# A change to a kernel

A Trainium2 kernel in raw Bass for eight cores. Each change is traced through the code before it is run; then its result is given, and at the end why.

## The inputs

From the reference program:

~~~python
kernel_name = 'mk_seq_preln_d1_jaxref_1024_80472a'
def setup_inputs(seed: int = 0):
    np.random.seed(seed)
    _w = jnp.asarray
    def _L0_attn_setup():
        import jax, jax.numpy as jnp
        import numpy as np
        B, S, D, H, DH, FF = (4, 4096, 1024, 16, 64, 4096)
        EPS = 1e-06
        def _layer_norm(x, g, b):
            m = jnp.mean(x, axis=-1, keepdims=True)
            v = jnp.mean(jnp.square(x - m), axis=-1, keepdims=True)
            return (x - m) * jax.lax.rsqrt(v + 1e-05) * g + b
        key = jax.random.key(seed)
        ks = jax.random.split(key, 8)
        s = 0.02
        return {'src': jax.random.normal(ks[0], (B, S, D), dtype=jnp.float32), 'Wq': jax.random.normal(ks[1], (D, H * DH), dtype=jnp.float32) * s, 'bq': jnp.zeros((H * DH,), jnp.float32), 'Wk': jax.random.normal(ks[2], (D, H * DH), dtype=jnp.float32) * s, 'bk': jnp.zeros((H * DH,), jnp.float32), 'Wv': jax.random.normal(ks[3], (D, H * DH), dtype=jnp.float32) * s, 'bv': jnp.zeros((H * DH,), jnp.float32), 'Wo': jax.random.normal(ks[4], (H * DH, D), dtype=jnp.float32) * s, 'bo': jnp.zeros((D,), jnp.float32), 'W1': jax.random.normal(ks[5], (D, FF), dtype=jnp.float32) * s, 'b1': jnp.zeros((FF,), jnp.float32), 'W2': jax.random.normal(ks[6], (FF, D), dtype=jnp.float32) * s, 'b2': jnp.zeros((D,), jnp.float32), 'g1': jnp.ones((D,), jnp.float32), 'be1': jnp.zeros((D,), jnp.float32), 'g2': jnp.ones((D,), jnp.float32), 'be2': jnp.zeros((D,), jnp.float32)}
    _L0_attn_in = _L0_attn_setup()
    def _L0_ffn_setup():
        import jax, jax.numpy as jnp
        import numpy as np
        R = 64
        key = jax.random.key(seed)
        k1, k2, k3 = jax.random.split(key, 3)
        B, S, D_IN, D_OUT = (8, 4096, 1024, 1024)
        x = jax.random.normal(k1, (B, S, D_IN), dtype=jnp.float32)
        weight = jax.random.normal(k2, (D_OUT, D_IN), dtype=jnp.float32) * (1.0 / np.sqrt(D_IN))
        disha = jax.random.normal(k3, (R, D_OUT), dtype=jnp.float32) * 0.01
        return {'x': x, 'weight': weight, 'disha': disha}
    _L0_ffn_in = _L0_ffn_setup()
    _d = {
        "L0_attn_src": _L0_attn_in["src"],
        "L0_attn_Wq": _L0_attn_in["Wq"],
        "L0_attn_bq": _L0_attn_in["bq"],
        "L0_attn_Wk": _L0_attn_in["Wk"],
        "L0_attn_bk": _L0_attn_in["bk"],
        "L0_attn_Wv": _L0_attn_in["Wv"],
        "L0_attn_bv": _L0_attn_in["bv"],
        "L0_attn_Wo": _L0_attn_in["Wo"],
        "L0_attn_bo": _L0_attn_in["bo"],
        "L0_attn_W1": _L0_attn_in["W1"],
        "L0_attn_b1": _L0_attn_in["b1"],
        "L0_attn_W2": _L0_attn_in["W2"],
        "L0_attn_b2": _L0_attn_in["b2"],
        "L0_attn_g1": _L0_attn_in["g1"],
        "L0_attn_be1": _L0_attn_in["be1"],
        "L0_attn_g2": _L0_attn_in["g2"],
        "L0_attn_be2": _L0_attn_in["be2"],
        "L0_ffn_weight": _L0_ffn_in["weight"],
        "L0_ffn_disha": _L0_ffn_in["disha"],
    }
    _x0 = _d["L0_attn_src"]
    _d["L0_attn_src"] = jax.random.normal(jax.random.fold_in(jax.random.key(seed), 1), (8, 4096, 1024), dtype=_x0.dtype)
    del _x0
    return _d
~~~

## The kernel

This version passes the check below. Parts that the changes do not touch are left out, as marked.

~~~python
import contextlib
import numpy as np
import ml_dtypes
import concourse.bass as bass
import concourse.mybir as mybir
from concourse.bass_utils import run_bass_kernel_spmd
F32 = mybir.dt.float32
BF16 = mybir.dt.bfloat16
U8 = mybir.dt.uint8
AF = mybir.ActivationFunctionType
ALU = mybir.AluOpType
S, D, P, T, H, DH, FF = 4096, 1024, 128, 32, 16, 64, 4096
NCH = D // P
NFCH = FF // P
NSUP = T // 2
NG = T // 4
HALF = 512
EPS_LN = 1e-5
EPS_Z = 1e-6
BF = np.dtype(ml_dtypes.bfloat16)
def build_nc():
# ... lines 22 to 33 left out
    b1_d = nc.dram_tensor("b1c", [P, NFCH], F32, kind="ExternalInput").ap()
# ... lines 35 to 41 left out
    idb_d = nc.dram_tensor("identb", [P, P], BF16, kind="ExternalInput").ap()
    one_d = nc.dram_tensor("onesb", [P, P], BF16, kind="ExternalInput").ap()
    out_d = nc.dram_tensor("out", [S, D], F32, kind="ExternalOutput").ap()
    qt_d = nc.dram_tensor("qt_s", [NSUP, P, 2, NCH, P], BF16, kind="Internal").ap()
# ... lines 46 to 48 left out
    with es:
# ... lines 50 to 53 left out
        def VB(off, n):
            return av[:, off:off + 2 * n].bitcast(BF16)
        def chunks(v):
            return v.rearrange("p (c s) -> p c s", c=NCH)
        w2_v = [VB(2048 * c, D) for c in range(NFCH)]
        REG = [65536 + 16384 * r for r in range(6)]
        w1_v = [chunks(VB(REG[j], NCH * D)) for j in range(4)]
        m_v = chunks(VB(REG[4], NCH * D))
        wf_v = chunks(VB(REG[5], NCH * D))
        wk_v = chunks(VB(REG[1], NCH * D))
        wv_v = chunks(VB(REG[4], NCH * D))
        wq_v = chunks(VB(REG[5], NCH * D))
        wo_v = chunks(VB(REG[2], NCH * D))
        W = 163840
        srcT = [chunks(VB(REG[3], NCH * 512)), chunks(VB(REG[3] + 8192, NCH * 512)),
                chunks(VB(W + 53248, NCH * 512))]
        xbuf = [VF(W, D), VF(W + 4096, D)]
        zf = VF(W + 8192, D)
        kacc = VF(W + 12288, D)
        xbst = VF(W + 16384, D)
        be2b = VF(W + 20480, D)
        kbf = [VB(W + 24576, D), VB(W + 26624, D)]
        vbf = [VB(W + 28672, D), VB(W + 30720, D)]
        srcbf = [VB(W + 32768, D), VB(W + 34816, D)]
        kahi, kalo = srcbf
        qst = [VB(W + 36864 + 4096 * h, 2 * D).rearrange("p (u c s) -> p u c s", u=4, c=4)
               for h in range(2)]
        zq = [VB(2048 * 31, 512), VB(2048 * 31 + 1024, 512)]
        bk1b = VF(W + 45056, D)
        eq = [VB(W + 49152, 512), VB(W + 50176, 512)]
        ebf, ebl = VB(W + 51200, D), VB(W + 20480, D)
        xe = [VF(2048 * (16 + 2 * k), D) for k in range(6)]
        kx = [VB(2048 * 28, D), VB(2048 * 29, D)]
        zf1, ebf1 = VF(2048 * 14, D), VB(2048 * 30, D)
        bkrow, onerow = VF(0, D)[0:1, :], VF(4096, P)[0:1, :]
        slot = [VF(W + 4096 * k, D) for k in range(6)]
        g1b, be1b = VF(W + 24576, D), VF(W + 28672, D)
        bob = VB(W + 57344, D)
        nb = VB(W + 34816, D)
        g2b = VF(W + 36864, D)
        dsh2 = g2b
        x1T = [chunks(VB(W + 45056, NCH * 256)), chunks(VB(W + 40960, NCH * 256))]
        hT = [VB(W + 49152 + 512 * k, 256) for k in range(3)]
        qs = VB(W + 51200, 2 * D).rearrange("p (u c s) -> p u c s", u=2, c=NCH)
        qs1 = VB(W + 20480, 2 * D).rearrange("p (u c s) -> p u c s", u=2, c=NCH)
        nT = chunks(VB(W + 55296, D))
        b2b = VB(W + 32768, D)
        ksb = VB(W + 59392, D).rearrange("p (c s) -> p c s", c=NCH)
# ... lines 102 to 108 stand in the diff
        b1c = VF(o + 512, NFCH)
        mrc = VF(o + 640, 2 * T).rearrange("p (k t) -> p k t", k=2)
        m0c, r0c = VF(o + 640, T), VF(o + 768, T)
        nm0c = VF(o + 896, T)
        bqc, bq1c = VF(o + 1024, NCH), VF(o + 1056, NCH)
        bvc, kscol = VF(o + 1088, NCH), VF(o + 1120, NCH)
        bnst = [VF(o + 1152 + 48 * k, 12).rearrange("p (k n) -> p k n", k=2) for k in range(6)]
        mvu = [VF(o + 1440 + 8 * k, 2) for k in range(2)]
        mvt = [VF(o + 1456 + 8 * k, 2) for k in range(2)]
        mvx = [VF(o + 1472 + 8 * k, 2) for k in range(2)]
        ru = [VF(o + 1488 + 4 * k, 1) for k in range(2)]
        rt = [VF(o + 1496 + 4 * k, 1) for k in range(2)]
        rx = [VF(o + 1504 + 4 * k, 1) for k in range(2)]
        ec, km1, kez, mhc = [VF(o + 1512 + 4 * k, 1) for k in range(4)]
        nc.const_aps.register(F32, EPS_LN, ec[:, 0:1])
        nc.const_aps.register(F32, -1.0, km1[:, 0:1])
        nc.const_aps.register(F32, EPS_Z, kez[:, 0:1])
        psY = es.enter_context(nc.psum_tensor("psY", [P, 2048], F32))
        psH = es.enter_context(nc.psum_tensor("psH", [P, 1024], F32))
        psS = es.enter_context(nc.psum_tensor("psS", [P, 1024], F32))
        psK, psV = psY[:, 0:1024], psY[:, 1024:2048]
        ybank = [psY[:, 512 * k:512 * (k + 1)] for k in range(4)]
# ... lines 131 to 139 left out
        s_id, s_const, s_rows = sema("id_in"), sema("const_in"), sema("rows_in")
# ... lines 141 to 152 left out
        s_out = [sema("out0"), sema("out1")]
# ... lines 154 to 157 left out
        a_src, a_tr, a_ev, a_k, a_v, a_z = (sema("a_src"), sema("a_tr"), sema("a_ev"),
                                            sema("a_k"), sema("a_v"), sema("a_z"))
        a_ke, a_kb, a_vb, a_kv, a_ks, a_xb = (sema("a_ke"), sema("a_kb"), sema("a_vb"),
# ... lines 161 to 169 left out
        b_h, b_g, b_y, b_yd = sema("b_h"), sema("b_g"), sema("b_y"), sema("b_yd")
        b_src, b_bo, b_at, b_t, b_bnt, b_mvt, b_rt = (sema("b_src"), sema("b_bo"), sema("b_at"),
                                                      sema("b_t"), sema("b_bnt"), sema("b_mvt"),
                                                      sema("b_rt"))
        b_gt, b_x1, b_x1b, b_b2, b_tx, b_xT = (sema("b_gt"), sema("b_x1"), sema("b_x1b"),
                                               sema("b_b2"), sema("b_tx"), sema("b_xT"))
        b_den, b_de, b_rc, b_qh = sema("b_den"), sema("b_de"), sema("b_rc"), sema("b_qh")
        b_u, b_bnu, b_mvu, b_ru, b_gu, b_xa = (sema("b_u"), sema("b_bnu"), sema("b_mvu"),
                                               sema("b_ru"), sema("b_gu"), sema("b_xa"))
        b_bnx, b_mvx, b_rx, b_n, b_tn, b_nT, b_wf, b_o = (
            sema("b_bnx"), sema("b_mvx"), sema("b_rx"), sema("b_n"), sema("b_tn"), sema("b_nT"),
            sema("b_wf"), sema("b_o"))
        e_cen, e_tn, e_nT, s_oe = sema("e_cen"), sema("e_tn"), sema("e_nT"), sema("oe_out")
        b_ws, b_et, b_eu, b_ex = sema("b_ws"), sema("b_et"), sema("b_eu"), sema("b_ex")
# ... lines 184 to 189 stand in the diff
                return VF(W + (55296, 34816)[k % 2], HALF)
            return slot[2 * (j % 3) + 1][:, HALF * (k % 2):HALF * (k % 2 + 1)]
        def qbuf(j):
            return qs1 if j == 1 else qs
        def k_bank(t):
            return [psK, psV, psH.ap(), psK][t] if t < 4 else psK
        def v_bank(t):
            return [psV, psH.ap(), psK, psV][t] if t < 4 else psV
        QL = NCH * NG - 10
        q_last = [sbank[0], ybank[2], ybank[3]]
# ... lines 200 to 215 left out
        def k_free(eng, t, done):
            if t >= 6:
                eng.wait_ge(done, t - 1)
            elif t >= 4:
# ... lines 220 to 228 left out
        def sync_a(sy):
            def x_load(t):
# ... lines 231 to 233 left out
                elif t >= 8:
# ... lines 235 to 281 left out
        def pool_a(gp):
            def k_sum(t):
# ... lines 284 to 286 left out
                else:
                    gp.wait_ge(a_ks, t)
                    gp.tensor_tensor(kacc[:, :], kacc[:, :], k_buf(t)[:, :],
                                     ALU.add).then_inc(a_ks, 1)
            def w2_load(c):
                gp.dma_start(w2_v[c][:, :], w2_d[c * P:(c + 1) * P, :]).then_inc(s_w2, 16)
            def w_load(t):
# ... lines 294 to 300 left out
                elif 16 <= t < 24:
# ... lines 302 to 304 left out
                elif 24 <= t < 29:
# ... lines 306 to 308 left out
            for w in range(NCH):
                gp.dma_start(wv_v[:, w, :], wv_d[w * P:(w + 1) * P, :]).then_inc(s_wv[w], 16)
# ... lines 311 to 322 left out
        def q_exp(sc, n):
# ... lines 324 to 327 left out
            sc.activation(eq[n % 2][:, :], q_bank(n), AF.Exp, bias=bqc[:, c:c + 1])
            sc.activation(zq[n % 2][:, :], q_bank(n), AF.Identity,
                          bias=bq1c[:, c:c + 1]).then_inc(a_qe, 1)
# ... lines 331 to 335 left out
        def act_a(sc):
            def rstd(t):
                sc.wait_ge(a_var, t + 1)
                sc.activation(r0c[:, t:t + 1], r0c[:, t:t + 1], AF.Ln, bias=EPS_LN).then_inc(a_ln, 1)
                sc.wait_ge(a_ln, t + 1)
                sc.activation(r0c[:, t:t + 1], r0c[:, t:t + 1], AF.Exp,
                              scale=-0.5).then_inc(a_rstd, 1)
            def k_exp(t):
# ... lines 344 to 346 left out
                elif t >= 2:
                    sc.wait_ge(a_kb, t - 1)
                sc.activation(e_buf(t)[:, :], z_buf(t)[:, :], AF.Exp, bias=-1.0).then_inc(a_ke, 1)
            def v_out(t):
                sc.wait_ge(a_v, t + 1)
                if t >= 2:
                    sc.wait_ge(a_kv, t - 1)
                sc.activation(vbf[t % 2][:, :], v_bank(t), AF.Copy).then_inc(a_vb, 1)
            def evac(t):
# ... lines 356 to 363 stand in the diff
            rstd(0)
            rstd(1)
            evac(0)
            evac(1)
            rstd(2)
            evac(2)
            rstd(3)
# ... lines 371 to 373 left out
            rstd(4)
# ... lines 375 to 377 left out
            rstd(5)
# ... lines 379 to 381 left out
            rstd(6)
            sc.wait_ge(a_mem, 6)
            for t in range(4, T):
                if 5 <= t < T - 2:
                    rstd(t + 2)
# ... lines 387 to 422 left out
        def dve_a(v):
            def stats(t):
                p = t % 2
                x_done(v, t)
                if t >= 2:
                    v.wait_ge(a_var, t - 1)
                v.bn_stats(bnst[p][:, 0, :], x_buf(t)[:, 0:512])
                v.bn_stats(bnst[p][:, 1, :], x_buf(t)[:, 512:1024]).then_inc(a_bn, 1)
                v.wait_ge(a_bn, t + 1)
                v.bn_aggr(mrc[:, :, t], bnst[p][:, :, :]).then_inc(a_var, 1)
            def norm(t):
                if t >= 8:
                    v.wait_ge(s_tr[t % 2], 16 * (t // 2 - 3))
                elif t >= 2:
# ... lines 437 to 440 left out
            def x_be2(t):
                if t == 0:
                    v.wait_ge(s_be2, 16)
                if t >= 9:
                    v.wait_ge(s_xbst, 16 * (t - 8))
                elif t < 8:
                    v.wait_ge(a_src, t + 1)
                v.tensor_tensor(xbst[:, :] if t >= 8 else x_buf(t)[:, :], x_buf(t)[:, :],
                                be2b[:, :], ALU.add).then_inc(a_xb, 1)
            def k_in(t):
                v.wait_ge(a_k, t + 1)
                if t >= 4:
                    v.wait_ge(a_kb, t)
                elif t >= 2:
                    v.wait_ge(a_kb, t - 1)
                elif t == 0:
                    v.wait_ge(a_mem, 6)
                v.tensor_tensor(z_buf(t)[:, :], k_bank(t), bk1b[:, :], ALU.add).then_inc(a_z, 1)
            def k_out(t):
                v.wait_ge(a_ke, t + 1)
                k_free(v, t, a_kv)
                k_free(v, t, a_ks)
                v.scalar_tensor_tensor(k_buf(t)[:, :], e_buf(t)[:, :], 1.0, z_buf(t)[:, :], ALU.min,
                                       ALU.max).then_inc(a_kb, 1)
            v.memset(onerow, 1.0).then_inc(a_one, 1)
            v.memset(ec[:, 0:1], EPS_LN).then_inc(a_mem, 1)
# ... lines 467 to 469 left out
            stats(0)
            norm(0)
            stats(1)
# ... lines 473 to 475 left out
            v.tensor_scalar(bk1b[:, :], psH[:, :], 1.0, None, ALU.add).then_inc(a_mem, 1)
            v.tensor_scalar(bq1c[:, :], bqc[:, :], 1.0, None, ALU.add).then_inc(a_mem, 1)
            stats(2)
            norm(2)
            stats(3)
            norm(3)
            k_in(0)
            k_in(1)
            k_out(0)
            k_in(2)
            k_out(1)
            k_in(3)
            stats(4)
            norm(4)
            k_out(2)
# ... lines 491 to 502 stand in the diff
                for n in q_slots(t)[0]:
                    q_out(v, n)
                if t == T - 2:
                    last_prep(v)
                if t + 3 < T:
                    stats(t + 3)
                if 6 <= t < T - 2:
# ... lines 510 to 518 stand in the diff
                te.wait_ge(a_vb, T)
            elif n >= QL + 3:
                te.wait_ge(a_qe, n - 2)
            elif n >= 2:
                te.wait_ge(a_qe, n - 1)
            elif n == 1:
                te.wait_ge(a_ev, 6)
            for w in range(NCH):
                ii = te.matmul(q_bank(n), wq_v[:, w, c * P:(c + 1) * P], srcT[g % 3][:, w, :],
                               start=(w == 0), stop=(w == NCH - 1))
            ii.then_inc(a_q, 1)
        def kv_sum(te, t):
            te.wait_ge(a_kb, t + 1)
            te.wait_ge(a_vb, t + 1)
            for c in range(NCH):
                ii = te.matmul(psH[:, c * P:(c + 1) * P], vbf[t % 2][:, c * P:(c + 1) * P],
                               k_buf(t)[:, c * P:(c + 1) * P],
                               start=(t == 0 and c in (0, 4)), stop=(t == T - 1 and c in (3, 7)))
            ii.then_inc(a_kv, 1)
        def pe_a(te):
            def src_tr(t):
# ... lines 540 to 542 left out
                else:
                    te.wait_ge(s_id, 16)
                for c in range(NCH):
                    ii = te.transpose(psT[:, c * P:(c + 1) * P],
                                      srcbf[t % 2][:, c * P:(c + 1) * P], identb[:, :])
                ii.then_inc(a_tr, 1)
            def proj(t, ps, wgt, done):
                lo = (t % 4) * P
                for w in range(NCH):
                    for nh in range(2):
                        ii = te.matmul(ps[:, nh * 512:(nh + 1) * 512],
                                       srcT[(t // 4) % 3][:, w, lo:lo + P],
                                       wgt[:, w, nh * 512:(nh + 1) * 512],
                                       start=(w == 0), stop=(w == NCH - 1))
                ii.then_inc(done, 1)
            def part(t, w, ps, wgt, done):
                for nh in range(2):
                    ii = te.matmul(ps[:, nh * 512:(nh + 1) * 512],
# ... lines 561 to 563 left out
                if w == NCH - 1:
                    ii.then_inc(done, 1)
            te.wait_ge(s_bk, 16)
            te.wait_ge(a_one, 1)
            for nh in range(2):
                ii = te.matmul(psH[:, nh * 512:(nh + 1) * 512], onerow,
                               bkrow[:, nh * 512:(nh + 1) * 512], start=True, stop=True)
            ii.then_inc(a_bk, 1)
# ... lines 572 to 596 left out
            proj(3, k_bank(3), wk_v, a_k)
            te.wait_ge(a_z, 3)
            for w in range(NCH):
                te.wait_ge(s_wv[w], 16)
                part(0, w, v_bank(0), wv_v, a_v)
                part(1, w, v_bank(1), wv_v, a_v)
                if w == 3:
                    te.wait_ge(a_z, 4)
                    for u in range(3):
                        part(2, u, v_bank(2), wv_v, a_v)
# ... lines 607 to 615 stand in the diff
            te.wait_ge(a_vb, 3)
            proj(4, psK, wk_v, a_k)
            kv_sum(te, 2)
            te.wait_ge(a_vb, 4)
            proj(4, psV, wv_v, a_v)
            kv_sum(te, 3)
            for t in range(5, T):
                if t >= 6:
# ... lines 624 to 627 left out
                proj(t, psK, wk_v, a_k)
# ... lines 629 to 632 left out
                te.wait_ge(a_vb, t)
                proj(t, psV, wv_v, a_v)
# ... lines 635 to 637 left out
        def x_in(sy, j, sub):
            sy.dma_start(home(j, sub)[:, :], x_d[(2 * j + sub) * P:(2 * j + sub + 1) * P, :]
                         ).then_inc(s_xs[sub], 16)
        def src_norm(sc, j, sub):
            t = 2 * j + sub
            sc.wait_ge(s_xs[sub], 16 * (j + 1))
            sc.activation(home(j, sub)[:, :], home(j, sub)[:, :], AF.Identity,
                          bias=nm0c[:, t:t + 1], scale=r0c[:, t:t + 1]).then_inc(b_src, 1)
        def bo_add(gp, j, sub):
            gp.wait_ge(b_src, 2 * j + sub + 1)
            gp.tensor_tensor(home(j, sub)[:, :], home(j, sub)[:, :], bob[:, :],
                             ALU.add).then_inc(b_bo, 1)
        def attn(te, j, sub, nh, bank):
            for c in range(NCH):
                ii = te.matmul(bank, qbuf(j)[:, sub, c, :],
                               m_v[:, c, nh * HALF:(nh + 1) * HALF], start=(c == 0),
                               stop=(c == NCH - 1))
            ii.then_inc(b_at, 1)
        def t_add(v, j, sub, nh, bank):
            half = home(j, sub)[:, nh * HALF:(nh + 1) * HALF]
            v.wait_ge(b_at, 4 * j + 2 * sub + nh + 1)
            v.wait_ge(b_bo, 2 * j + sub + 1)
            v.tensor_tensor(half, bank, half, ALU.add).then_inc(b_t, 1)
        def t_stats(v, j, sub):
            n = 2 * j + sub + 1
            v.wait_ge(b_t, 2 * n)
            v.bn_stats(bnst[sub][:, 0, :], home(j, sub)[:, 0:512])
            v.bn_stats(bnst[sub][:, 1, :], home(j, sub)[:, 512:1024]).then_inc(b_bnt, 1)
            v.wait_ge(b_bnt, n)
            v.bn_aggr(mvt[sub][:, :], bnst[sub][:, :, :]).then_inc(b_mvt, 1)
        def t_rstd(gp, j, sub):
            gp.wait_ge(b_mvt, 2 * j + sub + 1)
            gp.tensor_scalar(rt[sub][:, :], mvt[sub][:, 1:2], EPS_LN, None,
                             ALU.add).then_inc(b_et, 1)
            gp.wait_ge(b_et, 2 * j + sub + 1)
            gp.tensor_tensor(rt[sub][:, :], rt[sub][:, :], mhc[:, :], ALU.pow).then_inc(b_rt, 1)
        def x1(v, j, sub):
            n, hm = 2 * j + sub + 1, home(j, sub)
# ... lines 676 to 680 left out
            v.scalar_tensor_tensor(hm[:, :], hm[:, :], rt[sub][:, 0:1], be1b[:, :], ALU.mult,
                                   ALU.add).then_inc(b_x1, 1)
        def x1_cast(sc, j, sub):
            sc.wait_ge(b_x1, 2 * j + sub + 1)
# ... lines 685 to 689 left out
            elif 2 * j + sub >= 1:
# ... lines 691 to 693 left out
            sc.activation(nb[:, :], home(j, sub)[:, :], AF.Copy).then_inc(b_x1b, 1)
        def b2_add(gp, j, sub):
            gp.wait_ge(b_x1b, 2 * j + sub + 1)
            gp.wait_ge(b_x1, 2 * j + sub + 1)
            gp.tensor_tensor(home(j, sub)[:, :], home(j, sub)[:, :], b2b[:, :],
                             ALU.add).then_inc(b_b2, 1)
        def x1_turn(sy, j, sub):
            sy.wait_ge(b_x1b, 2 * j + sub + 1)
            sy.wait_ge(b_h, NFCH * (j - 1))
            sy.dma_start_transpose(x1T[j % 2][:, :, sub * P:(sub + 1) * P], nb[:, :]
                                   ).then_inc(s_tx[sub], 16)
        def n_turn(sy, j, sub):
            sy.wait_ge(b_n, 2 * j + sub + 1)
            if 4 * j + 2 * sub > 0:
                sy.wait_ge(b_wf, 4 * j + 2 * sub)
            sy.dma_start_transpose(nT[:, :, :], nb[:, :]).then_inc(s_tn[sub], 16)
        def x1_tr(te, j, sub, bank):
            te.wait_ge(b_x1b, 2 * j + sub + 1)
            for c in range(NCH):
                ii = te.transpose(bank[:, c * P:(c + 1) * P], nb[:, c * P:(c + 1) * P],
                                  identb[:, :])
            ii.then_inc(b_tx, 1)
# ... lines 716 to 723 left out
        def den(te, j, k, bank, done):
            for c in (2 * k, 2 * k + 1):
                lo = 256 * (c % 2)
                ii = te.matmul(bank[:, lo:lo + 256].rearrange("p (u s) -> p u s", u=2),
                               ksb[:, c, :], qbuf(j)[:, :, c, :], start=(c % 2 == 0),
                               stop=(c % 2 == 1))
            ii.then_inc(done, 1)
        def den_out(sc, j, k, bank):
# ... lines 732 to 734 left out
            elif j >= 3:
                sc.wait_ge(s_out[1], 16 * (j - 2))
            sc.activation(ring(j, k), bank, AF.Identity, bias=EPS_Z).then_inc(b_de, 1)
# ... lines 738 to 749 left out
        def u_add(v, j, k):
            half = home(j, k // 2)[:, (k % 2) * HALF:(k % 2 + 1) * HALF]
            v.wait_ge(b_yd, 4 * j + k + 1)
            v.wait_ge(b_b2, 2 * j + k // 2 + 1)
            v.tensor_tensor(half, ybank[k], half, ALU.add).then_inc(b_u, 1)
        def u_stats(v, j, sub):
            n = 2 * j + sub + 1
            v.wait_ge(b_u, 2 * n)
            v.bn_stats(bnst[2 + sub][:, 0, :], home(j, sub)[:, 0:512])
            v.bn_stats(bnst[2 + sub][:, 1, :], home(j, sub)[:, 512:1024]).then_inc(b_bnu, 1)
            v.wait_ge(b_bnu, n)
            v.bn_aggr(mvu[sub][:, :], bnst[2 + sub][:, :, :]).then_inc(b_mvu, 1)
        def u_rstd(gp, j, sub):
            gp.wait_ge(b_mvu, 2 * j + sub + 1)
            gp.tensor_scalar(ru[sub][:, :], mvu[sub][:, 1:2], EPS_LN, None,
                             ALU.add).then_inc(b_eu, 1)
            gp.wait_ge(b_eu, 2 * j + sub + 1)
            gp.tensor_tensor(ru[sub][:, :], ru[sub][:, :], mhc[:, :], ALU.pow).then_inc(b_ru, 1)
        def u_gain(v, j, sub):
# ... lines 769 to 771 left out
            v.wait_ge(b_mvu, 2 * j + sub + 1)
            v.scalar_tensor_tensor(hm[:, :], hm[:, :], mvu[sub][:, 0:1], g2b[:, :], ALU.subtract,
                                   ALU.mult).then_inc(b_gu, 1)
        def xa(v, j, sub):
            n, hm = 2 * j + sub + 1, home(j, sub)
            v.wait_ge(b_gu, n)
            v.wait_ge(b_ru, n)
            v.wait_ge(s_xb, 16 * n)
            v.scalar_tensor_tensor(hm[:, :], hm[:, :], ru[sub][:, 0:1], side(j)[:, :], ALU.mult,
                                   ALU.add).then_inc(b_xa, 1)
# ... lines 782 to 786 left out
        def x_rstd(gp, j, sub):
            gp.wait_ge(b_mvx, 2 * j + sub + 1)
            gp.tensor_scalar(rx[sub][:, :], mvx[sub][:, 1:2], EPS_LN, None,
                             ALU.add).then_inc(b_ex, 1)
# ... lines 791 to 803 left out
        def final(te, j, sub, nh, bank):
            te.wait_ge(s_tn[sub], 16 * (j + 1))
            for c in range(NCH):
                ii = te.matmul(bank, nT[:, c, :], wf_v[:, c, nh * HALF:(nh + 1) * HALF],
                               start=(c == 0), stop=(c == NCH - 1))
            ii.then_inc(b_wf, 1)
        def o_add(v, j, sub, nh, bank):
            half = home(j, sub)[:, nh * HALF:(nh + 1) * HALF]
            v.wait_ge(b_wf, 4 * j + 2 * sub + nh + 1)
            v.tensor_tensor(half, bank, half, ALU.add).then_inc(b_o, 1)
        def o_store(sy, j, sub):
            t = 2 * j + sub
            sy.wait_ge(b_o, 2 * t + 2)
            sy.dma_start(out_d[t * P:(t + 1) * P, :], home(j, sub)[:, :]).then_inc(s_out[sub], 16)
# ... lines 818 to 858 left out
        def pool_f(gp):
# ... lines 860 to 862 left out
            for c in (29, 30):
                gp.dma_start(w2_v[c][:, :], w2_d[c * P:(c + 1) * P, :]).then_inc(s_w2, 16)
# ... lines 865 to 884 left out
            gp.dma_start(w2_v[c][:, :], w2_d[c * P:(c + 1) * P, :]).then_inc(s_w2b, 16)
        def act_f(sc):
# ... lines 887 to 891 left out
            def z_inv(k):
# ... lines 893 to 895 left out
                sc.activation(zring[k % 2], sbank[1], AF.Ln, bias=EPS_Z).then_inc(f_ln, 1)
                sc.wait_ge(f_ln, k + 1)
                sc.activation(zring[k % 2], zring[k % 2], AF.Exp, scale=-1.0).then_inc(f_z, 1)
# ... lines 899 to 921 left out
        def dve_f(v):
            def m_out(j):
                c, nh = j // 2, j % 2
                v.wait_ge(f_m, j + 1)
                v.tensor_copy(m_v[:, c, nh * HALF:(nh + 1) * HALF], mbank[j % 4]).then_inc(f_md, 1)
# ... lines 927 to 940 left out
            for r in range(2):
                x, y = r * DH, (r + 1) * DH
                v.wait_ge(f_kv, r + 1)
                v.tensor_tensor(kzp[x:y, :, x:y], kvp[x:y, :, x:y], ztmp[x:y, :, x:y],
                                ALU.add).then_inc(f_kvz, 1)
# ... lines 946 to 989 left out
            v.scalar_tensor_tensor(nb[:, :], hm[:, :], rt[1][:, 0:1], be1b[:, :], ALU.mult,
                                   ALU.add).then_inc(b_x1b, 1)
# ... lines 992 to 994 left out
            v.tensor_copy(x1T[0][:, :, P:2 * P], chunks(hbf)).then_inc(b_xT, 1)
            q_out(v, QL + 9)
            v.scalar_tensor_tensor(hm[:, :], hm[:, :], rt[1][:, 0:1], be1b[:, :], ALU.mult,
                                   ALU.add).then_inc(b_x1, 1)
        def pe_f(te):
            def m_proj(j):
# ... lines 1001 to 1006 left out
                te.matmul(mbank[j % 4], kvz[:, c * P:(c + 1) * P],
                          wo_v[:, c, nh * HALF:(nh + 1) * HALF], start=True,
# ... lines 1009 to 1016 left out
            def attn_00(nh):
                for c in range(NCH):
# ... lines 1019 to 1023 left out
                    ii = te.matmul(mbank[nh], qs[:, 0, c, :], m_v[:, c, nh * HALF:(nh + 1) * HALF],
                                   start=(c == 0), stop=(c == NCH - 1))
                ii.then_inc(b_at, 1)
# ... lines 1027 to 1031 left out
            for part in sums:
                if part is kbf[1]:
                    te.wait_ge(a_kb, T)
                for nh in range(2):
                    ii = te.matmul(psK[:, nh * 512:(nh + 1) * 512], onesb[:, :],
                                   part[:, nh * 512:(nh + 1) * 512], start=(part is kahi),
                                   stop=(part is kbf[1]))
            ii.then_inc(f_kr, 1)
            kv_sum(te, T - 1)
            te.wait_ge(a_qe, QL)
            for c in range(NCH):
                for part in sums:
                    ii = te.matmul(ps_ks[:, c:c + 1], part[:, c * P:(c + 1) * P], onesb[:, 0:1],
                                   start=(c == 0 and part is kahi),
                                   stop=(c == NCH - 1 and part is kbf[1]))
            ii.then_inc(f_ks, 1)
# ... lines 1048 to 1067 left out
            attn(te, 0, 1, 0, ybank[0])
            attn(te, 0, 1, 1, ybank[1])
# ... lines 1070 to 1076 left out
        def sync_b(sy, i):
# ... lines 1078 to 1086 left out
            else:
                sy.wait_ge(b_xa, 2 * i - 1)
                xb_in(sy, i - 1, 1)
                n_turn(sy, i - 1, 0)
                if i + 1 < NSUP:
                    sy.wait_ge(b_xa, 2 * i)
                    x_in(sy, i + 1, 1)
                n_turn(sy, i - 1, 1)
                if i + 2 < NSUP:
                    sy.wait_ge(b_at, 4 * (i + 2))
                    q_in(sy, i + 2)
# ... lines 1098 to 1104 stand in the diff
                if i >= 1:
# ... lines 1106 to 1113 stand in the diff
                c, lo = h // 2, HALF * (h % 2)
                gp.wait_ge(s_wf[h % 2], 16 * (h // 2 + 1))
                if h == 0:
                    gp.wait_ge(s_dsh, 16)
                gp.tensor_tensor(wf_v[:, c, lo:lo + HALF], zring[h % 2], dsh2[:, lo:lo + HALF],
                                 ALU.add).then_inc(b_ws, 1)
            if i == 0:
                bo_add(gp, 1, 0)
# ... lines 1122 to 1140 left out
            else:
                u_rstd(gp, i - 1, 0)
                u_rstd(gp, i - 1, 1)
                x_rstd(gp, i - 1, 0)
                if i + 1 < NSUP:
                    t_rstd(gp, i + 1, 0)
                x_rstd(gp, i - 1, 1)
                if i + 1 < NSUP:
# ... lines 1149 to 1152 left out
            if i + 2 < NSUP:
                bo_add(gp, i + 2, 0)
        LAST = NSUP - 1
        EARLY = NFCH - len(hL)
        def h_buf(n):
            c = n - NFCH * LAST
            return hL[c - EARLY] if c >= EARLY else hT[n % 3]
        def y_done(n):
            return n + 1 - (n + 1) // NFCH
        def act_b(sc, i):
            pre, post, far = i + 1 < NSUP, i >= 1, i + 2 < NSUP
            for c in range(NFCH):
                n = NFCH * i + c
# ... lines 1166 to 1169 left out
                elif n == 2:
                    sc.wait_ge(a_qt, NCH * NG)
                if n >= 3 and n < NFCH * LAST + EARLY:
                    if c == 2:
                        sc.wait_ge(b_yd, 4 * i)
                    else:
                        sc.wait_ge(b_y, y_done(n - 3))
                sc.activation(h_buf(n)[:, :], hbank[n % 2], AF.Gelu,
                              bias=b1c[:, c:c + 1]).then_inc(b_g, 1)
                if c == 13 and pre and post:
                    src_norm(sc, i + 1, 1)
                if c in (3, 4, 6, 8) and not post:
                    den_out(sc, 1, c // 2 - 1, sbank[0 if c in (3, 6) else 1])
                if c == 1 and not post:
                    src_norm(sc, 1, 1)
                if c == (16 if post else 18) and pre:
                    x1_cast(sc, i + 1, 0)
                if c == 20 and not post:
                    x1_out(sc, 1, 0, sbf[0])
                if c == (20 if post else 22) and far:
                    den_out(sc, i + 2, 0, sbank[0])
                if c == (21 if post else 22) and pre:
                    x1_cast(sc, i + 1, 1)
                if c == (22 if post else 23) and far:
                    den_out(sc, i + 2, 1, sbank[1])
                if c == 25 and not post:
                    x1_out(sc, 1, 1, sbf[1])
                if c == (24 if post else 25) and far:
                    den_out(sc, i + 2, 2, sbank[0])
                if c == (26 if post else 27) and far:
                    den_out(sc, i + 2, 3, sbank[1])
                if c == (28 if post else 30) and far:
                    src_norm(sc, i + 2, 0)
        def dve_b(v, i):
            pre, post, far = i + 1 < NSUP, i >= 1, i + 2 < NSUP
            if post:
# ... lines 1206 to 1210 left out
            if pre:
                t_add(v, i + 1, 0, 0, sbank[0])
                t_add(v, i + 1, 0, 1, sbank[1])
            if post:
# ... lines 1215 to 1219 left out
            if pre:
                t_stats(v, i + 1, 0)
            if post:
                n_norm(v, i - 1, 0)
            if pre:
                x1(v, i + 1, 0)
            if post:
                xa(v, i - 1, 1)
                n_norm(v, i - 1, 1)
                o_add(v, i - 1, 0, 0, sbank[0])
                o_add(v, i - 1, 0, 1, sbank[1])
            if pre:
                t_add(v, i + 1, 1, 0, sbank[0])
# ... lines 1233 to 1239 stand in the diff
                for k in range(4):
                    q_scale(v, i + 2, k)
        def y_step(te, n):
            i, c = n // NFCH, n % NFCH
            te.wait_ge(b_g, n + 1)
            if n == 0:
                te.wait_ge(s_w2, 16 * (NFCH - 1))
                te.wait_ge(a_qe, NCH * NG)
            if n == NFCH - 1:
                te.wait_ge(s_w2b, 16)
            for k in range(2 if n >= NFCH * LAST + EARLY else 4):
                if c == 0 and i >= 1:
                    te.wait_ge(b_u, 4 * (i - 1) + k + 1)
                ii = te.matmul(ybank[k], h_buf(n)[:, (k // 2) * P:(k // 2 + 1) * P],
                               w2_v[c][:, (k % 2) * HALF:(k % 2 + 1) * HALF], start=(c == 0),
                               stop=(c == NFCH - 1))
                if c == NFCH - 1:
                    ii.then_inc(b_yd, 1)
            if c < NFCH - 1:
                ii.then_inc(b_y, 1)
        def pe_b(te, i):
            pre, post, far = i + 1 < NSUP, i >= 1, i + 2 < NSUP
            for c in range(NFCH):
                n = NFCH * i + c
                if c == 0 and i < 2:
                    te.wait_ge(b_xT, 2 * i + 2)
                elif c == 0:
# ... lines 1267 to 1272 left out
                for w in range(NCH):
                    ii = te.matmul(hbank[n % 2], w1_v[c // NCH][:, w, (c % NCH) * P:(c % NCH + 1) * P],
                                   x1T[i % 2][:, w, :], start=(w == 0), stop=(w == NCH - 1))
                ii.then_inc(b_h, 1)
                if n >= 1:
                    y_step(te, n - 1)
                if c in (2, 3, 5, 7) and not post:
                    if c == 2:
                        te.wait_ge(s_q1, 16)
                    elif c >= 5:
                        te.wait_ge(b_de, c // 2 - 1)
                    den(te, 1, c // 2 if c > 2 else 0, sbank[0 if c in (2, 5) else 1], b_den)
                if c == (0 if post else 13) and pre:
# ... lines 1286 to 1288 left out
                if c == (1 if post else 14) and pre:
                    attn(te, i + 1, 0, 1, sbank[1])
                if c == 12 and post:
                    if pre:
                        te.wait_ge(b_t, 4 * (i + 1) + 1)
                    else:
                        te.wait_ge(b_o, 4 * (i - 2) + 3)
                    if i == 1:
                        te.wait_ge(b_ws, 16)
                    final(te, i - 1, 0, 0, sbank[0])
                if c == 13 and post:
                    if pre:
                        te.wait_ge(b_t, 4 * (i + 1) + 2)
                    else:
                        te.wait_ge(b_o, 4 * (i - 2) + 4)
                    final(te, i - 1, 0, 1, sbank[1])
                if c == (14 if post else 15) and pre:
                    if post:
                        te.wait_ge(b_o, 4 * (i - 1) + 1)
                    else:
                        te.wait_ge(b_t, 4 * (i + 1) + 1)
                    attn(te, i + 1, 1, 0, sbank[0])
                if c == (15 if post else 16) and pre:
                    if post:
                        te.wait_ge(b_o, 4 * (i - 1) + 2)
# ... lines 1314 to 1330 stand in the diff
                    x1_tr(te, 1, 0, sbf[0])
                if c == (20 if post else 21) and far:
                    te.wait_ge(s_q, 16 * (i + 2))
                    if post:
                        te.wait_ge(b_o, 4 * (i - 1) + 3)
                    else:
                        te.wait_ge(b_xT, 3)
                    den(te, i + 2, 0, sbank[0], b_den)
                if c == (21 if post else 22) and far:
                    if post:
                        te.wait_ge(b_o, 4 * (i - 1) + 4)
                    else:
                        te.wait_ge(b_t, 4 * (i + 1) + 4)
                    den(te, i + 2, 1, sbank[1], b_den)
                if c == 24 and not post:
                    te.wait_ge(b_de, 6)
                    x1_tr(te, 1, 1, sbf[1])
                if c == (23 if post else 24) and far:
                    te.wait_ge(b_de, 4 * (i + 1) + 1)
                    den(te, i + 2, 2, sbank[0], b_den)
                if c == (25 if post else 26) and far:
                    if post:
                        te.wait_ge(b_de, 4 * (i + 1) + 2)
                    else:
                        te.wait_ge(b_xT, 4)
                    den(te, i + 2, 3, sbank[1], b_den)
        eF = [[psH[:, 0:512], psH[:, 512:1024]], [ybank[0], ybank[1]]]
# ... lines 1358 to 1364 stand in the diff
            sy.wait_ge(s_out[0], 16 * NSUP)
            sy.wait_ge(s_out[1], 16 * NSUP)
# ... lines 1367 to 1380 stand in the diff
            sc.wait_ge(b_o, 4 * LAST + 4)
            sc.dma_start(out_d[(T - 1) * P:T * P, HALF:D], home(LAST, 1)[:, HALF:D]
                         ).then_inc(s_oe, 16)
        def dve_e(v):
            def sums(sub):
                n, hm = 2 * LAST + sub + 1, home(LAST, sub)
                for nh in range(2):
                    u_add(v, LAST, 2 * sub + nh)
                    v.wait_ge(b_u, 4 * LAST + 2 * sub + nh + 1)
                    ii = v.bn_stats(bnst[2 + sub][:, nh, :], hm[:, nh * HALF:(nh + 1) * HALF])
                ii.then_inc(b_bnu, 1)
                v.wait_ge(b_bnu, n)
                v.bn_aggr(mvu[sub][:, :], bnst[2 + sub][:, :, :]).then_inc(b_mvu, 1)
            def centre(sub):
                v.wait_ge(b_mvx, 2 * LAST + sub + 1)
                if sub == 0:
                    v.wait_ge(s_tn[1], 16 * LAST)
                for nh in range(2):
                    v.tensor_scalar(nbL[sub][:, nh * HALF:(nh + 1) * HALF],
                                    home(LAST, sub)[:, nh * HALF:(nh + 1) * HALF],
                                    mvx[sub][:, 0:1], None, ALU.subtract).then_inc(e_cen, 1)
# ... lines 1402 to 1408 stand in the diff
                                           ALU.add).then_inc(b_o, 1)
            for sub in range(2):
                sums(sub)
# ... lines 1412 to 1441 stand in the diff
                        for c in range(4 * nc4, 4 * nc4 + 4):
                            ii = te.matmul(eF[sub][nh], nTL[sub][:, c, :],
                                           wf_v[:, c, nh * HALF:(nh + 1) * HALF],
# ... lines 1445 to 1450 stand in the diff
                sync_a(sy)
                sync_f(sy)
                for i in range(NSUP):
                    sync_b(sy, i)
                sync_e(sy)
            @blk.gpsimd
            def _(gp):
                pool_a(gp)
                pool_f(gp)
                for i in range(NSUP):
# ... lines 1461 to 1463 left out
            def _(sc):
                act_a(sc)
                act_f(sc)
                for i in range(NSUP):
# ... lines 1468 to 1470 left out
            def _(v):
                dve_a(v)
                dve_f(v)
                for i in range(NSUP):
# ... lines 1475 to 1477 left out
            def _(te):
                pe_a(te)
                pe_f(te)
                for i in range(NSUP):
# ... lines 1482 to 1484 left out
def kernel(**inputs):
# ... lines 1486 to 1492 left out
    shared = {
# ... lines 1494 to 1498 left out
        "b1c": cols("L0_attn_b1", NFCH),
# ... lines 1500 to 1502 left out
        "identb": np.eye(P, dtype=np.float32).astype(BF),
# ... lines 1504 to 1514 left out
~~~

## The check

Each version is built for the chip and then run in the instruction-level simulator with its race detector on. The run must end, and the outputs must be finite and agree with the reference within bounds. A version can fail by a data race, a semaphore race, a deadlock, NaN or inf, wrong values, a read of memory that it has not written, or a refusal by the build. The simulator fills memory that was never written with NaN and refuses most reads of bytes that still belong to an earlier tile. The race detector takes semaphore waits and drains, with what follows from them, as order. Queue order serves between TensorE's matmuls and transposes, except in the row-tile case below; on another engine it does not order a compute instruction's write after an earlier compute instruction's read, whatever the distance. It also counts as data races, when nothing orders them, two engines on one PSUM bank and 32-partition quadrant, reads included; two matmuls from different row tiles of one tiling mode into one bank and quadrant; and two Pool instructions in which different Q7 cores both read or both write the same 16 partitions, the cores being counted from each operand's start partition. A wait on an engine's compute instruction covers its earlier compute instructions. Most reads of SBUF or PSUM bytes last written under another tensor's name are refused, padding included.

## Change 1, to the kernel above

~~~diff
--- before.py
+++ after.py
@@ -102,7 +102,7 @@
         kvz = VB(W + 55296, D)
         hL = [VB(b + 512 * k, 256) for b in (W + 45056, W + 51200, W + 57344) for k in range(8)]
         nbL = [nb, b2b]
-        nTL = [nT, chunks(VB(W + 24576, D))]
+        nTL = [chunks(VB(W + 28672, D)), chunks(VB(W + 24576, D))]
         o = W + 61440
         identb = VB(o, P)
         onesb = VB(o + 256, P)
@@ -184,6 +184,8 @@
         def home(j, sub):
             return slot[2 * (j % 3) + sub]
         def side(j):
+            if j == NSUP - 1:
+                return slot[2 * ((j + 1) % 3) + 1]
             return slot[2 * ((j + 2) % 3) + 1]
         def ring(j, k):
             if j == 1:
@@ -356,8 +358,8 @@
                 g, lo = t // 4, (t % 4) * P
                 sc.wait_ge(a_tr, t + 1)
                 sc.activation(srcT[g % 3][:, :, lo:lo + P], chunks(psT), AF.Copy).then_inc(a_ev, 1)
+            sc.dma_start(identb[:, :], idb_d).then_inc(s_id, 16)
             sc.dma_start(bkrow, bkb_d[0:1, :]).then_inc(s_bk, 16)
-            sc.dma_start(identb[:, :], idb_d).then_inc(s_id, 16)
             sc.dma_start(bqc[:, :], bqc_d).then_inc(s_const, 16)
             sc.wait_ge(a_mem, 3)
             sc.activation(rx[0][:, :], ec[:, :], AF.Exp)
@@ -491,12 +493,19 @@
             k_out(3)
             stats(5)
             norm(5)
-            for t in range(4):
-                x_be2(t)
+            k_in(4)
+            x_be2(0)
+            x_be2(1)
+            k_out(4)
             stats(6)
             norm(6)
-            for t in range(4, T):
-                if 5 <= t < T - 2:
+            x_be2(2)
+            x_be2(3)
+            stats(7)
+            x_be2(4)
+            x_be2(5)
+            for t in range(5, T):
+                if t < T - 2:
                     norm(t + 2)
                 k_in(t)
                 k_out(t)
@@ -510,9 +519,9 @@
                     x_be2(t + 2)
                 for n in q_slots(t)[1]:
                     q_out(v, n)
-                if t in (4, 5):
-                    x_be2(2 * t - 4)
-                    x_be2(2 * t - 3)
+                if t == 5:
+                    x_be2(6)
+                    x_be2(7)
         def q_proj(te, n):
             g, c = n // NCH, n % NCH
             if n in (QL + 1, QL + 2):
@@ -607,9 +616,10 @@
                 if w >= 3:
                     part(2, w, v_bank(2), wv_v, a_v)
             src_tr(4)
+            te.wait_ge(a_vb, 1)
+            proj(3, v_bank(3), wv_v, a_v)
             te.wait_ge(a_vb, 2)
             kv_sum(te, 0)
-            proj(3, v_bank(3), wv_v, a_v)
             kv_sum(te, 1)
             src_tr(5)
             te.wait_ge(a_ev, 5)
@@ -1098,7 +1108,8 @@
                 if i + 1 < NSUP:
                     x1_turn(sy, i + 1, 0)
                 o_store(sy, i - 1, 0)
-                o_store(sy, i - 1, 1)
+                if i + 1 < NSUP:
+                    o_store(sy, i - 1, 1)
                 if i + 1 < NSUP:
                     x1_turn(sy, i + 1, 1)
             if i + 2 < NSUP:
@@ -1106,8 +1117,10 @@
                     sy.wait_ge(s_out[0], 16 * i)
                 x_in(sy, i + 2, 0)
                 sy.wait_ge(b_qh, 4 * (i + 2))
+            elif i + 1 < NSUP:
+                sy.wait_ge(s_out[1], 16 * i)
             else:
-                sy.wait_ge(s_out[1], 16 * i)
+                sy.wait_ge(s_out[1], 16 * (i - 1))
             xb_in(sy, i, 0)
         def pool_b(gp, i):
             def w_sum(h):
@@ -1233,7 +1246,7 @@
                 t_add(v, i + 1, 1, 1, sbank[1])
                 t_stats(v, i + 1, 1)
                 x1(v, i + 1, 1)
-            if post:
+            if post and pre:
                 o_add(v, i - 1, 1, 0, sbank[0])
                 o_add(v, i - 1, 1, 1, sbank[1])
             if far:
@@ -1314,17 +1327,11 @@
                     else:
                         te.wait_ge(b_t, 4 * (i + 1) + 2)
                     attn(te, i + 1, 1, 1, sbank[1])
-                if c == 16 and post:
-                    if pre:
-                        te.wait_ge(b_t, 4 * (i + 1) + 3)
-                    else:
-                        te.wait_ge(b_o, 4 * (i - 1) + 1)
+                if c == 16 and post and pre:
+                    te.wait_ge(b_t, 4 * (i + 1) + 3)
                     final(te, i - 1, 1, 0, sbank[0])
-                if c == 17 and post:
-                    if pre:
-                        te.wait_ge(b_t, 4 * (i + 1) + 4)
-                    else:
-                        te.wait_ge(b_o, 4 * (i - 1) + 2)
+                if c == 17 and post and pre:
+                    te.wait_ge(b_t, 4 * (i + 1) + 4)
                     final(te, i - 1, 1, 1, sbank[1])
                 if c == 19 and not post:
                     te.wait_ge(b_t, 4 * (i + 1) + 3)
@@ -1358,7 +1365,12 @@
         def sync_e(sy):
             sy.wait_ge(b_xa, 2 * LAST + 1)
             xb_in(sy, LAST, 1)
-            o_store(sy, LAST, 0)
+            sy.wait_ge(b_o, 4 * LAST)
+            sy.dma_start(out_d[(T - 2) * P:(T - 1) * P, :], home(LAST, 0)[:, :]
+                         ).then_inc(s_out[0], 16)
+            sy.wait_ge(b_o, 4 * LAST + 2)
+            sy.dma_start(out_d[(T - 3) * P:(T - 2) * P, :], home(LAST - 1, 1)[:, :]
+                         ).then_inc(s_out[1], 16)
             sy.wait_ge(b_o, 4 * LAST + 3)
             sy.dma_start(out_d[(T - 1) * P:T * P, 0:HALF], home(LAST, 1)[:, 0:HALF]
                          ).then_inc(s_out[1], 16)
@@ -1367,14 +1379,22 @@
             sy.wait_ge(s_oe, 16)
         def pool_e(gp):
             for sub in range(2):
-                u_rstd(gp, LAST, sub)
                 x_rstd(gp, LAST, sub)
         def act_e(sc):
+            def rstd(sub):
+                n = 2 * LAST + sub + 1
+                sc.wait_ge(b_mvu, n)
+                sc.activation(ru[sub][:, :], mvu[sub][:, 1:2], AF.Ln, bias=EPS_LN).then_inc(b_eu, 1)
+                sc.wait_ge(b_eu, n)
+                sc.activation(ru[sub][:, :], ru[sub][:, :], AF.Exp, scale=-0.5).then_inc(b_ru, 1)
+            sc.wait_ge(b_x1, 2 * LAST + 1)
+            sc.activation(rt[0][:, :], ec[:, :], AF.Exp)
+            rstd(0)
             for sub in range(2):
+                if sub == 1:
+                    rstd(1)
                 for nh in range(2):
                     sc.wait_ge(e_tn, 2 * sub + nh + 1)
-                    if nh == 0:
-                        sc.wait_ge(b_wf, 4 * LAST)
                     sc.activation(nTL[sub][:, 4 * nh:4 * nh + 4, :],
                                   sbf[nh][:, 0:HALF].rearrange("p (c s) -> p c s", c=4),
                                   AF.Copy).then_inc(e_nT, 1)
@@ -1402,7 +1422,7 @@
             def scaled(sub):
                 for nh in range(2):
                     half = home(LAST, sub)[:, nh * HALF:(nh + 1) * HALF]
-                    v.wait_ge(b_wf, 4 * LAST + 2 * sub + nh + 1)
+                    v.wait_ge(b_wf, 4 * LAST - 2 + 4 * sub + nh + 1)
                     if nh == 0:
                         v.wait_ge(b_rx, 2 * LAST + sub + 1)
                     v.scalar_tensor_tensor(half, eF[sub][nh], rx[sub][:, 0:1], half, ALU.mult,
@@ -1412,30 +1432,26 @@
                 u_gain(v, LAST, sub)
                 xa(v, LAST, sub)
                 centre(sub)
-            for sub in range(2):
-                scaled(sub)
+            scaled(0)
+            for nh in range(2):
+                half = home(LAST - 1, 1)[:, nh * HALF:(nh + 1) * HALF]
+                v.wait_ge(b_wf, 4 * LAST + nh + 1)
+                v.tensor_tensor(half, ybank[2 + nh], half, ALU.add).then_inc(b_o, 1)
+            scaled(1)
         def pe_e(te):
-            y_step(te, NFCH * NSUP - 1)
-            for k in (2, 3):
-                for c in range(EARLY, NFCH):
-                    ii = te.matmul(ybank[k], hL[c - EARLY][:, P:2 * P],
-                                   w2_v[c][:, (k % 2) * HALF:(k % 2 + 1) * HALF], start=False,
-                                   stop=(c == NFCH - 1))
-                ii.then_inc(b_yd, 1)
-            for sub in range(2):
+            def turn(sub):
                 for nh in range(2):
                     te.wait_ge(e_cen, 2 * sub + nh + 1)
                     if sub == 1:
                         te.wait_ge(e_nT, nh + 1)
-                    elif nh == 0:
-                        te.wait_ge(b_o, 4 * LAST)
+                    else:
+                        te.wait_ge(b_o, 4 * LAST - 2)
                     for c in range(4):
                         ii = te.transpose(sbf[nh][:, c * P:(c + 1) * P],
                                           nbL[sub][:, nh * HALF + c * P:nh * HALF + (c + 1) * P],
                                           identb[:, :])
                     ii.then_inc(e_tn, 1)
-                if sub == 1:
-                    te.wait_ge(b_u, 4 * LAST + 2)
+            def last(sub):
                 for nc4 in range(2):
                     te.wait_ge(e_nT, 2 * sub + nc4 + 1)
                     for nh in range(2):
@@ -1445,6 +1461,21 @@
                                            start=(c == 0), stop=(c == NCH - 1))
                         if nc4 == 1:
                             ii.then_inc(b_wf, 1)
+            y_step(te, NFCH * NSUP - 1)
+            for k in (2, 3):
+                for c in range(EARLY, NFCH):
+                    ii = te.matmul(ybank[k], hL[c - EARLY][:, P:2 * P],
+                                   w2_v[c][:, (k % 2) * HALF:(k % 2 + 1) * HALF], start=False,
+                                   stop=(c == NFCH - 1))
+                ii.then_inc(b_yd, 1)
+            turn(0)
+            last(0)
+            te.wait_ge(b_u, 4 * LAST + 3)
+            final(te, LAST - 1, 1, 0, ybank[2])
+            turn(1)
+            te.wait_ge(b_u, 4 * LAST + 4)
+            final(te, LAST - 1, 1, 1, ybank[3])
+            last(1)
         with nc.Block("main", no_gpsimd_drain=True) as blk:
             @blk.sync
             def _(sy):
~~~

### Trace

1. The hunks, in order.
- `nTL[0]` moves from `nT` to W+28672 (the bytes of `be1b` and `vbf`).
- `side(15)` becomes `slot[3]` instead of `slot[5]`.
- ACT's start swaps two DMAs, on `s_id` and `s_bk`.
- `dve_a` moves `k_in(4)` and `k_out(4)` ahead of `stats(6)`, takes trip t = 4 out of the loop and spreads `x_be2(0..7)`. Semaphores a_k, a_z, a_ke, a_kb, a_var, a_xb.
- `q_out`'s neighbour: the `x_be2` tail stays only for t == 5.
- `pe_a`: `proj(3, v_bank(3))` goes before `kv_sum(0)`, after `a_vb` 1.
- `sync_b`, `dve_b`, `pe_b`: the store, adds and matmuls of tile (14, 1) leave trip i = 15.
- `sync_e`, `pool_e`, `act_e`, `dve_e`, `pe_e`: that tile is finished in the tail on ybank[2] and ybank[3], and the last `ru` moves from Pool to ACT. Semaphores b_o, b_wf, b_eu, b_ru, e_cen, e_tn, e_nT.

2. `nTL[0]`. The range is W+28672 to W+30720, the start of `be1b`. Its last `x1` use is tile 31, signalled by `b_x1`. The tail write follows `e_tn`, which follows `e_cen` from `centre(0)` on DVE, after every `x1` there. It closes through that semaphore chain. `nTL[1]` is unchanged.

3. `side(15)`. (15+1) % 3 = 1, so `slot[3]`. `home(14, 1)` = slot[2*2+1] = slot[5], which the delayed output now holds until the tail. `home(13, 1)` = slot[3], stored by `o_store(13, 1)` in trip i = 14. `xb_in(15, 0)` comes after `s_out[1] >= 16*(15-1)` = 224, the fourteenth store on that semaphore, which is tile (13, 1). The slot is free; it closes.

4. The two ACT DMAs have different semaphores and destinations: `identb` at o, `bkrow` at offset 0. Only issue order changes. It closes.

5. PE, `proj(3, v_bank(3))`. `v_bank(3)` is psV, holding V of tile 0. `a_vb >= 1` is its evacuation by `v_out(0)`. `k_bank(1)`, also psV, was drained by `k_in(1)`, before the earlier `wait_ge(a_z, 3)`. `kv_sum(0)` writes psH, which holds V of tile 1, and the `a_vb >= 2` wait stands before it. It closes.

6. DVE's early order. New sequence: `k_out(3)`, `stats(5)`, `norm(5)`, `k_in(4)`, `x_be2(0)`, `x_be2(1)`, `k_out(4)`, `stats(6)`, `norm(6)`. Question: can everything that `k_in(4)` and `k_out(4)` wait on happen before `stats(6)`?
- `k_in(4)` waits `a_k >= 5` and `a_kb >= 4`. The latter is `k_out(3)`, earlier on DVE. The former is `proj(4, psK)`, which needs `a_vb >= 3`, so `v_out(2)` on ACT. Where `v_out(2)` stands in ACT's stream is left out.
- `k_out(4)` has `v.wait_ge(a_ke, t + 1)`, that is 5. Only `k_exp` increments `a_ke`, so `k_exp(4)` must finish.

7. Where is `k_exp(4)` on ACT? Printed: `rstd(5)`, three lines left out, `rstd(6)`, `sc.wait_ge(a_mem, 6)`, then `for t in range(4, T)` with `rstd(t + 2)` from t = 5. ACT is not reordered by the diff. The loop starting at t = 4 is the natural place of `k_exp(4)`, but its call line is left out, so the placement needs a proof. `evac` and `v_out`, both printed, contain no `k_exp`.

8. Proof from the version that passes. There DVE runs `stats(6)`, `norm(6)`, then `k_in(4)`. `norm(6)` has to use r of tile 6: `k_in` only adds `bk1b` to the PSUM result, `k_exp` applies `bias=-1.0` with no scale, and `evac` and `v_out` are plain `Copy`. So the per-token factor of the layer norm can enter only in `norm`, whose source is `r0c[:, 6]`, produced by `rstd(6)` on ACT. The operand lines of `norm` are left out, but a race-free read of `r0c` requires a wait that `rstd(6)` meets.

9. Suppose `k_exp(4)` stood before `rstd(6)` on ACT. `k_exp(4)` reads `z_buf(4)`, written by `k_in(4)`, which in the passing version follows `norm(6)`, which needs `rstd(6)`, which would queue behind `k_exp(4)`. That would be a cycle in a version that runs to its end. So `k_exp(4)` stands after `rstd(6)`. The Trainium skill's page on PSUM gives the ScalarE and VectorE queues as strict FIFO, so a blocked wait holds everything later in the stream.

10. The new cycle, with values.
- DVE at `k_out(4)`: waits `a_ke >= 5`; at most 4 have arrived, from `k_exp(0..3)`.
- ACT at `rstd(6)`: `sc.wait_ge(a_var, t + 1)` is `a_var >= 7`. `a_var` is raised once per `stats(t)`; `stats(0..5)` give 6.
- The seventh increment is the `bn_aggr` of `stats(6)`, issued on DVE only after `k_out(4)`.
- `k_exp(4)` is behind `rstd(6)`.
DVE waits on ACT and ACT on DVE. No other printed `.then_inc` raises `a_var` or `a_ke`. PE cannot help, since neither semaphore is its own.

11. Could the steady loop show that such an order works? At t = 5, DVE does `norm(7)`, `k_in(5)`, `k_out(5)`, and ACT does `rstd(7)` first. `stats(7)` is now ahead of the loop, so that trip would be consistent: stats run before the matching `k_out`. Only the t = 4 piece breaks the rule, because `stats(6)` comes after `k_out(4)`. The suspicion does not close.

12. The tail, briefly. `b_wf` reaches 4*15−2 = 58 before the tail; `last(0)` brings 60, the two `final` calls 61 and 62, and `last(1)` 64. `scaled(0)` waits 59 and 60, the plain adds 61 and 62, `scaled(1)` 63 and 64. `b_o` goes from 58 to 60, 62 and 64, matching the `sync_e` waits 60, 62 and 63 and ACT's 64. On PE, `final(..., ybank[2])` waits `b_u >= 63`, the read of that bank by `u_add`. `turn(1)` waits `e_cen` 3 and 4, which DVE issues before `scaled(0)`, so no cycle is seen there.

13. Weighing. The tail's counts close. In the opening phase, DVE's `k_out(4)` and ACT's `rstd(6)` block each other on every schedule, from the printed order plus the placement derived in step 9. Only the unseen `norm` operand could upset that derivation, and the absence of a scale elsewhere speaks against it. The forecast is a run that hangs early, before phase B.

Verdict before the run: it deadlocks (chance of passing: 4 in 100).

### Result

The version deadlocked.

~~~text
DeadlockException: Deadlock detected!
simulate(): machine quiescent with 5 timeline(s) still parked — deadlock:
  Core 0: ACT waits for DVE, DVE waits for ACT.
  Core 0: ACT is stuck at I-1537 (EventSemaphore, just before kernel.py:341): a_var (Sem165) is 6 and must be >= 7. DVE I-4105 (BNStatsAggregate, kernel.py:434) would add 1, but comes 9 instructions after I-4096, where DVE is stuck; 25 more instructions would add to it.
  Core 0: DVE is stuck at I-4096 (EventSemaphore, just before kernel.py:465): a_ke (Sem174) is 4 and must be >= 5. ACT I-1544 (Activation, kernel.py:351) would add 1, but comes 7 instructions after I-1537, where ACT is stuck; 27 more instructions would add to it.
  Core 0: PE is stuck at I-6792 (EventSemaphore, just before kernel.py:562): a_vb (Sem176) is 4 and must be >= 5. ACT I-1547 (Activation, kernel.py:356) would add 1, but comes 10 instructions after I-1537, where ACT is stuck; 27 more instructions would add to it.
  Core 0: SP is stuck at I-65 (EventSemaphore, just before kernel.py:251): a_src (Sem168) is 6 and must be >= 7. DVE I-4108 (TensorScalarPtr, kernel.py:441) would add 1, but comes 12 instructions after I-4096, where DVE is stuck; 25 more instructions would add to it.
  Core 0: PL is stuck at I-741 (EventSemaphore, just before kernel.py:291): a_kb (Sem175) is 4 and must be >= 5. DVE I-4099 (TensorScalarPtr, kernel.py:465) would add 1, but comes 3 instructions after I-4096, where DVE is stuck; 27 more instructions would add to it.
~~~

## Trying a fix

Step 10 found it. ACT's `a_var` 6 of 7 lacks `stats(6)`; DVE's `a_ke` 4 of 5 lacks `k_exp(4)`, seven ACT instructions behind. The repair here issues `stats(6)` before `k_out(4)`; `norm(6)` can stay after it, so both early K calls keep their lead.

~~~diff
--- before.py
+++ after.py
@@ -497,6 +497,6 @@
             x_be2(0)
             x_be2(1)
+            stats(6)
             k_out(4)
-            stats(6)
             norm(6)
             x_be2(2)
~~~

`stats(6)` lifts `a_var` to 7, so `rstd(6)` and then `k_exp(4)` can lift `a_ke` to 5. Its own `a_var >= 5` is already met, and no count total or buffer moves. `stats(7)` already precedes trip 5, so the slip does not recur. The risk is a second fault in the left-out `q_slots` past trip 5 or in `x_load`, or a race in the rewritten tail, none of which the hung run reached. The tail's counts close, which favours a pass. Chance of passing: 85 in 100.

The patched version passed the check.

The pass shows that moving `stats(6)` alone is enough; `norm(6)` stays behind `k_out(4)`. It ran in the simulator, not on a chip. The patch cures the fault and adds no wait. It gives up only the lead of `k_out(4)` over `stats(6)`. The forecast's "none of which the hung run reached" is false for `x_load`: `stats(0)` to `stats(5)` had read loaded tiles. The code shows no second place to mend.

## Why change 1 failed

An increment of the waiting engine that another engine needs before it can answer a wait must be issued ahead of that wait. The rule comes from the code's waits and the order of the two streams. In the passing kernel `stats(6)` and `norm(6)` preceded the loop whose first trip did `k_in(4)` and `k_out(4)`, and that order protected the lines. The PSUM page calls the ScalarE and VectorE queues strict FIFO, so a chip would hang on the same waits (not run).

The trace in hindsight. The forecast was right, by the real cause, and step 10 decided it. Step 9's placement of `k_exp(4)` behind `rstd(6)` rested on left-out call lines and on `norm`'s unseen operands; the message's instruction numbers confirm it. Steps 8 and 9 inferred that soundly from the passing order.

Step 3 gives a wrong reason for a right end. `home(13, 1)` is not the last holder of `slot[3]`: `side(14)` is (14+2) % 3 = 1, so `slot[3]` too, and `xb_in(14, 0)` and `xb_in(14, 1)` fill it after `s_out[1]` has reached 224. What `xb_in(15, 0)` must follow is the read of `slot[3]` by `xa(14, 1)`. The wait on `b_n` at 30 in `n_turn(14, 1)`, earlier in the same SP trip, serves for that, since `n_norm(14, 1)` follows `xa(14, 1)` on DVE (its lines are left out). Step 7's "ACT is not reordered by the diff" is true of `act_a` from `rstd(0)` on, which is the part the argument uses; two DMAs before it are swapped, as steps 1 and 4 say.

Step 12's counts hold: `b_wf` and `b_o` both end at 64. No second fault was named, and none showed: the patched version keeps that tail and passed.

To carry over. When a block with a cross-engine wait is moved earlier on one engine, list which increments now come after it there, and check that the other engine needs none of them before the one being waited for.
